# A change to a kernel

A Trainium2 kernel in raw Bass. Each change is traced through the code before it is run; then its result is given, and at the end why.

## The inputs

From the reference program:

~~~python
kernel_name = 'mk_gnn_resnorm_d4_gnn_r64_f388a5'
~~~

The reference program's inputs, by name, type and shape:

~~~text
x: float32 [50000, 256]
src: int32 [12500]
dst: int32 [12500]
edge_attr_64: float32 [12500, 64]
L0_gnn_W1: float32 [256, 8, 32]
L0_gnn_a_src1: float32 [8, 32]
L0_gnn_a_dst1: float32 [8, 32]
L0_gnn_b1: float32 [256]
L0_gnn_W2: float32 [256, 1, 256]
L0_gnn_a_src2: float32 [1, 256]
L0_gnn_a_dst2: float32 [1, 256]
L0_gnn_b2: float32 [256]
L1_gnn_Wq: float32 [256, 256]
L1_gnn_bq: float32 [256]
L1_gnn_Wk: float32 [256, 256]
L1_gnn_bk: float32 [256]
L1_gnn_Wv: float32 [256, 256]
L1_gnn_bv: float32 [256]
L2_gnn_W1: float32 [320, 256]
L2_gnn_b1: float32 [256]
L2_gnn_W2: float32 [256, 256]
L2_gnn_b2: float32 [256]
L2_gnn_Wg: float32 [320, 256]
L2_gnn_bg: float32 [256]
L2_gnn_gamma: float32 [256]
L2_gnn_beta: float32 [256]
L3_gnn_W_in: float32 [256, 256]
L3_gnn_b_in: float32 [256]
L3_gnn_W_out: float32 [256, 256]
L3_gnn_b_out: float32 [256]
~~~

## The kernel

This version passes the check below. Parts that the changes do not touch are left out, as marked.

~~~python
import itertools
from contextlib import ExitStack, contextmanager
import numpy as np
import concourse.bass as bass
from concourse import mybir
P = 128
F32 = mybir.dt.float32
I32 = mybir.dt.int32
ALU = mybir.AluOpType
ACT = mybir.ActivationFunctionType
AXX = mybir.AxisListType.X
BIG = 1e30
# ... lines 13 to 15 left out
class Stage:
    count = 0
    def __init__(self, nc):
        self.nc, self.sems, self.ctx = nc, [], ExitStack()
        Stage.count += 1
        self.tag = f"s{Stage.count}_"
    def __enter__(self):
        return self
    def sb(self, name, shape, dt=F32, n=None):
        if n is None:
            return self.ctx.enter_context(self.nc.sbuf_tensor(self.tag + name, shape, dt))
        return [self.ctx.enter_context(self.nc.sbuf_tensor(f"{self.tag}{name}{i}", shape, dt)) for i in range(n)]
    def ps(self, name, n):
        return [self.ctx.enter_context(self.nc.psum_tensor(f"{self.tag}{name}{i}", [P, 512], F32)) for i in range(n)]
    def sem(self, name, n=None):
        got = [self.nc.alloc_semaphore(self.tag + (name if n is None else f"{name}{i}")) for i in range(n or 1)]
        self.sems += got
        return got[0] if n is None else got
# ... lines 34 to 38 left out
def upto(sems, u, j, back=0, inc=1):
    n = len(sems)
    assert back <= n
    return sems[(u - back) % n], (j + 1 if u >= back else j + 0) * inc
class Chain:
    def __init__(self, eng, sem, per=None, turn=0):
        self.eng, self.sem, self.per = eng, sem, per
        self.base, self.k = (0 if per is None else turn * per), 0
# ... lines 47 to 49 left out
    def wait(self):
        self.eng.wait_ge(self.sem, self.base + self.k)
    def close(self):
        assert self.k == self.per, (self.k, self.per)
def heads(ap, h):
    return ap.rearrange("p (h j) -> p h j", h=h)
def col(ap, t):
    return ap[:, bass.ds(t, 1)]
def tile_of(tab, t):
    return tab[bass.ds(t, 1)].rearrange("o p d -> (o p) d")
class Net:
    def __init__(self, nc, a, ctx, edge_ctx):
        self.nc, self.a = nc, a
        self.N, self.D = a["x"].shape
        self.T = T = a["key_rows"].shape[0]
        self.R = R = T * P
        self.H, self.DE = 8, a["edge_attr_t"].shape[0]
        D, H = self.D, self.H
        self.C = C = D // P
        assert T % 4 == 0 and T <= P and C == 2 and self.N < OFF_TABLE
        dram = lambda name, shape, dt=F32: nc.dram_tensor(name, shape, dt).ap()
        self.proj_dst = dram("proj_dst", [T, P, D])
        self.out1 = dram("out1", [2 * R, D])
        self.x1 = dram("x1", [2 * R, D])
        self.x2 = dram("x2", [2 * R, D])
        self.msg = dram("msg", [T, P, D])
# ... lines 76 to 78 left out
        self.eq_tab = dram("eq_tab", [T, P, P])
        self.ends = dram("ends", [T, 2, D])
        self.rep = dram("rep", [self.N, 1], I32)
        sb = lambda name, shape, dt=F32: ctx.enter_context(nc.sbuf_tensor(name, shape, dt))
# ... lines 83 to 90 left out
        self.ident = sb("ident", [P, P])
        self.ones = sb("ones", [P, P])
        self.neg_half = sb("neg_half", [P, 8])
        self.index = sb("index", [P, T, 4], I32)
        self.upper = sb("upper", [T, T])
        self.table_row = sb("table_row", [P, T], I32)
        self.inv_deg = sb("inv_deg", [P, T])
        self.bound_row = sb("bound_row", [T, 1], I32)
        self.first_row = sb("first_row", [T, 1], I32)
        self.bound_node = sb("bound_node", [T, 1], I32)
# ... lines 101 to 108 stand in the diff
        self.w_m1 = sb("w_m1", [P, C, D])
        self.w_m1e = sb("w_m1e", [self.DE, D])
        self.w_g = sb("w_g", [P, C, D])
        self.w_ge = sb("w_ge", [self.DE + 1, D])
        self.w_m2 = sb("w_m2", [P, C, D])
        self.att2 = sb("att2", [P, 2, D])
        self.row_names = ["b_in"]
        self.rows1 = sb("rows1", [1, 1, D])
        self.key_in = sb("key_in", [P, T])
# ... lines 118 to 125 left out
        self.pen_last = sb("pen_last", [T, P])
        self.is_rep = sb("is_rep", [T, P])
        self.pos = sb("pos", [P, T])
# ... lines 129 to 144 stand in the diff
        self.diag = st.sb("seg_diag", [T, 2, H, T])
        self.ends = st.sb("seg_ends", [T, 2, H])
        self.cross = st.sb("seg_cross", [T, 2, H])
        self.ask = st.sem("seg_ask")
        self.got = st.sem("seg_got")
        self.bank = st.ps("seg_bank", 4)
        self.asked = 0
        self.given = 0
    def cross_pe(self, pe, n, is_max):
        T, net, nc, bank = self.T, self.net, self.net.nc, self.bank
# ... lines 155 to 172 left out
        T, net, nc, m = self.T, self.net, self.net.nc, n * P
        V = nc.vector
# ... lines 175 to 194 left out
    def max_dve(self, ch, tot, val, n):
        T, net, nc, m = self.T, self.net, self.net.nc, n * P
        V = nc.vector
# ... lines 198 to 210 left out
        half = (n + 1) // 2
# ... lines 212 to 226 left out
def setup(net):
    nc, a, T, D, H, C, N, R = net.nc, net.a, net.T, net.D, net.H, net.C, net.N, net.R
    with Stage(nc) as st:
# ... lines 230 to 237 left out
        prod = st.sb("prod", [P, D])
# ... lines 239 to 259 left out
        v_ready = st.sem("v_ready")
        v_used = st.sem("v_used")
# ... lines 262 to 268 stand in the diff
        loads = [
            (net.index[:, :, 0:2], a["index_cols"]), (key_in_i[:], a["key_in_cols"]), (key_int[:], a["key_rows"]),
            (net.w1x[:, :, 0:D], chunks(a["w1"])), (net.w1s[:, :, 0:D], chunks(a["w1"])), (net.w2[:], chunks(a["w2"])),
# ... lines 272 to 281 left out
        def _(sp):
            with nc.allow_non_contiguous_dma("three biases as columns, once"):
                for dst, src in loads:
                    sp.dma_start(dst, src).then_inc(loaded, 16)
# ... lines 286 to 334 left out
        def _(act):
            act.wait_ge(transposed, 1)
            for m in range(C):
                mv = nc.scalar.activation(w1t[:, m, :], bank[m][:, 0:D], ACT.Copy)
            mv.then_inc(w1t_ready, 1)
            act.wait_ge(transposed, 2)
            for c in range(C):
                mv = nc.scalar.activation(net.w12[:, c, :], bank[2 + c][:, 0:D], ACT.Copy)
            mv.then_inc(w12_ready, 1)
        @block.vector
        def _(dve):
# ... lines 346 to 379 left out
            for k in range(2):
                ch.wait()
                for c in range(C):
                    ch(V.tensor_copy(rep_col[:, c * P:(c + 1) * P], att_col[:, k, c:c + 1].broadcast_to([P, P])))
                ch.wait()
                dve.sem_inc(v_ready, 1)
# ... lines 386 to 391 stand in the diff
            ch(V.tensor_tensor(prod[:], prod[:], net.bc["b1"][:], ALU.mult))
            ch.wait()
            ch(V.tensor_reduce(net.b1_dot[:], prod[:], AXX, ALU.add))
# ... lines 395 to 454 left out
def ln_stats(net, dve, chain, j, S, ready, parts, var, slots=None):
    V = net.nc.vector
# ... lines 457 to 479 left out
    return net.nc.scalar.activation(out, x, ACT.Identity, bias=s[:, 12 + i:13 + i], scale=s[:, 20 + i:21 + i])
# ... lines 481 to 491 left out
def rows2(net, tab, t, i):
    return tab[bass.ds(t * P + i * net.R, P), :]
def keys_of(net, t):
    return net.a["key_out"][bass.ds(t, 1), :].broadcast_to([P, P])
# ... lines 496 to 498 left out
    G, POWERS, POWERED = 2, 4, 8
    def __init__(self, net, ctx, tag, units):
        nc = net.nc
        self.net, self.nc, self.D, self.C, self.N, self.tag, self.ctx = net, nc, net.D, net.C, net.N, tag, ctx
        self.rows = self.G * P
        self.units = units
        G, C, D = self.G, net.C, net.D
        self.U = self.sb("u", [P, G, D], 2)
# ... lines 507 to 510 left out
        self.S = self.sb("small", [P, 48], 2)
# ... lines 512 to 518 left out
    def sb(self, name, shape, n=None):
        if n is None:
            return self.ctx.enter_context(self.nc.sbuf_tensor(f"{self.tag}_{name}", shape, F32))
        return [self.ctx.enter_context(self.nc.sbuf_tensor(f"{self.tag}_{name}{i}", shape, F32)) for i in range(n)]
    def sem(self, name):
        return self.nc.alloc_semaphore(f"{self.tag}_{name}")
# ... lines 525 to 528 left out
    def past(eng, sem, value):
        if not isinstance(value, int) or value > 0:
            eng.wait_ge(sem, value)
    def transpose(self, pe, j, u):
        pe.wait_ge(self.x3_ready, j * 2 + (u + 1))
        self.past(pe, self.x3t_ready, j * 2 + u)
        for c in range(self.C):
            for g in range(self.G):
                mm = self.nc.tensor.transpose(self.tp[:, (2 * c + g) * P:(2 * c + g + 1) * P], self.X3[u][:, g, c * P:(c + 1) * P], self.net.ident[:])
        mm.then_inc(self.x3t_made, 1)
# ... lines 539 to 554 left out
        V, s = self.nc.vector, self.S[u]
# ... lines 556 to 559 left out
        V = self.nc.vector
        ch = Chain(dve, self.z_chain, 6, j * 2 + u)
# ... lines 562 to 570 left out
        V, s = self.nc.vector, self.S[u]
# ... lines 572 to 599 left out
        G, C, D = self.G, net.C, net.D
        self.XT = self.sb("xt", [P, C, G * P], 2)
        self.W = self.sb("w", [P, G, D], 2)
        self.HT = self.sb("ht", [P, C, G * P])
        self.xt_in = [self.sem(f"xt_loaded{u}") for u in range(2)]
        self.stored = [self.sem(f"stored{u}") for u in range(2)]
        self.ht_ready, self.out_made, self.w_made, self.w_ready, self.var5_ready, self.var5_eps, self.dev5, self.o_ready = (
            self.sem(n) for n in ("ht_ready", "out_made", "w_made", "w_ready", "var5_ready", "var5_eps", "dev5", "o_ready"))
        self.x3_free = self.w_made
    def banks(self, pr, tp, hd, op):
        self.pr, self.tp, self.hd, self.op = pr, tp, hd, op
# ... lines 611 to 614 left out
    def load(self, sp, j, u):
        self.past(sp, self.projected, j * 2 + (u - 1))
        row = self.first_row(j, u)
        sp.dma_start(self.XT[u][:], self.net.a["x_t"][:, bass.ds(row, self.rows)].rearrange("(c p) n -> p c n", p=P)).then_inc(self.xt_in[u], 16)
# ... lines 619 to 622 left out
        row = self.first_row(j, u)
# ... lines 624 to 669 left out
        V = self.nc.vector
# ... lines 671 to 674 left out
        V.tensor_tensor(self.W[u][:], self.W[u][:], self.net.bc["b_out"][:].unsqueeze(1).broadcast_to([P, self.G, self.D]), ALU.add).then_inc(self.w_ready, 1)
# ... lines 676 to 753 left out
        G, D = self.G, net.D
        self.X1 = self.sb("x1_rows", [P, G, D], 2)
        self.X2 = self.sb("x2_rows", [P, G, D], 2)
        self.H = self.sb("h_rows", [P, G, D], 2)
# ... lines 758 to 765 left out
        row = self.net.R + (2 * j + u) * self.rows
# ... lines 767 to 775 left out
        net, D = self.net, self.D
# ... lines 777 to 801 left out
        V, s = self.nc.vector, self.S[u]
# ... lines 803 to 806 left out
def project1(net):
    nc, a, D, C, T, H, R = net.nc, net.a, net.D, net.C, net.T, net.H, net.R
    NX, NH, AHEAD = 6, 4, 4
    with Stage(nc) as st:
        src = Sources(net, st.ctx)
        X = st.sb("a_x", [P, 2, D], n=NX)
        XT = st.sb("a_xt", [P, 4, P], n=2)
# ... lines 814 to 816 left out
        EQ = st.sb("a_equal", [P, P], n=NH)
        KI = st.sb("a_key_in", [P, T])
        got, k_in, hs_out, hd_out, eq_out = (st.sem(f"a_{n}", m) for n, m in (
            ("gathered", NX), ("keys_loaded", NH), ("hs_stored", NH), ("hd_stored", NH), ("equal_stored", NH)))
        tp_made, xt_ready, projected_d, projected_s, projected, hs_ready, hd_ready, eq_made, ki_ready = (st.sem(f"a_{n}") for n in (
            "transposed", "xt_ready", "projected_d", "projected_s", "projected", "hs_ready", "hd_ready", "equal_made", "key_in_ready"))
        hds, hss = (st.ps(f"a_ps_{n}", 2) for n in ("d", "s"))
        tps, prs = st.ps("a_ps", 2)
        src.banks(*st.ps("a_ps_rows", 2))
        TURNS = src.units + 5
        past = src.past
        block = st.ctx.enter_context(nc.Block())
        @block.sync
        def _(sp):
# ... lines 831 to 855 left out
            for n in range(NH):
                for done in (hs_out[n], hd_out[n], eq_out[n]):
                    sp.wait_ge(done, 16 * (T // NH))
            for u in range(2):
                for done in (src.x1_out[u], src.x2_out[u], src.h_out[u]):
                    sp.wait_ge(done, 16 * (src.units // 2))
        @block.gpsimd
        def _(gp):
            def get(t):
                if t < T:
                    past(gp, tp_made, t - NX + 1)
                    for i in range(2):
                        gather(net, X[t % NX][:, i, :], a["x"], net.index[:, t, i:i + 1]).then_inc(got[t % NX], 16)
# ... lines 869 to 879 left out
        def _(pe):
# ... lines 881 to 887 left out
            def project(t):
                if t < T:
                    hd, hs, xt = hds[t % 2], hss[t % 2], XT[t % 2]
# ... lines 891 to 901 stand in the diff
                    for c in range(C):
                        mm = nc.tensor.matmul(prs[:, t % 2 * D:(t % 2 + 1) * D], xt[:, c, :], net.w12[:, c, :], start=c == 0, stop=c == C - 1)
# ... lines 904 to 916 left out
        def _(act):
            def move_x(t):
                if t < T:
                    act.wait_ge(tp_made, t + 1)
                    past(act, projected, t - 1)
                    nc.scalar.activation(XT[t % 2][:].rearrange("p k e -> p (k e)"), tps[:, :], ACT.Copy).then_inc(xt_ready, 1)
            def move_hd(t):
                if t < T:
# ... lines 925 to 931 stand in the diff
                if v := src.at(j, u, 4):
                    src.silu_rows(act, *v)
# ... lines 934 to 946 left out
        def _(dve):
            V = nc.vector
            def move_hs(t):
                if t < T:
# ... lines 951 to 957 stand in the diff
                                        net.c12[:].unsqueeze(1).broadcast_to([P, 2, D]), ALU.add).then_inc(src.u_ready, 1)
            def equal(t):
                if t < T:
                    dve.wait_ge(k_in[t % NH], 16 * (t // NH + 1))
                    past(dve, eq_out[t % NH], 16 * (t // NH))
                    V.tensor_scalar(EQ[t % NH][:], KO[t % NH][:], KI[:, t:t + 1], None, ALU.is_equal).then_inc(eq_made, 1)
            V.tensor_copy(KI[:], net.key_in[:]).then_inc(ki_ready, 1)
# ... lines 965 to 985 left out
def softmax(net, layer):
    nc, T, H = net.nc, net.T, net.H
    n = 1 if layer == 2 else H
# ... lines 989 to 999 stand in the diff
        reps_out = st.sem("sm_reps_stored")
        srcs = [(L, h) for h in range(n)] + ([(S, h) for h in range(n)] if own else [])
        block = st.ctx.enter_context(nc.Block())
# ... lines 1003 to 1010 stand in the diff
                k_all = 2 * H if own else H
                for b in range(k_all // 4):
                    for k in range(4):
# ... lines 1014 to 1020 stand in the diff
            seg.cross_pe(pe, n, True)
            seg.cross_pe(pe, n, False)
            pe.wait_ge(w_ready, 1)
            for b in range(-(-len(srcs) // 4)):
                for i, (buf, h) in enumerate(srcs[4 * b:4 * b + 4]):
                    mm = nc.tensor.transpose(bank[b][:, i * T:(i + 1) * T], buf[:, h * P:(h + 1) * P], net.ident[0:T, 0:T])
                mm.then_inc(cols_ready, 1)
        @block.scalar
# ... lines 1029 to 1035 stand in the diff
                    dst = L if b < 2 else S
                    nc.scalar.activation(dst[:, (b % 2) * 4 * P:(b % 2 + 1) * 4 * P], bank[b][0:T, :], ACT.Copy).then_inc(rows_moved, 1)
            act.wait_ge(exp_ask, 1)
            if own:
                nc.scalar.activation(S[:, 0:m], S[:, 0:m], ACT.Exp)
            nc.scalar.activation(L[:, 0:m], L[:, 0:m], ACT.Exp).then_inc(exp_done, 1)
# ... lines 1042 to 1045 left out
        @block.vector
        def _(dve):
            V = nc.vector
# ... lines 1049 to 1057 stand in the diff
            else:
                dve.wait_ge(rows_moved, (2 * H if own else H) // 4)
            for buf in (L, S) if own else (L,):
# ... lines 1061 to 1096 left out
        if layer == 1:
            @block.gpsimd
            def _(gp):
                for t in range(T):
# ... lines 1101 to 1141 stand in the diff
    first(0)
# ... lines 1143 to 1230 stand in the diff
            ch(V.tensor_tensor(net.src_rep[:], net.src_rep[:], behind[:], ALU.subtract))
            ch.wait()
            ch(V.tensor_tensor(net.src_rep[:], net.src_rep[:], is_dst[:], ALU.mult))
            ch.wait()
# ... lines 1235 to 1240 stand in the diff
    with Stage(nc) as st:
        J = st.sb("c_junk", [P, D], n=2)
        got = st.sem("c_gathered", T // CHUNK)
        dot = st.sem("c_dot_ready")
        assert T % CHUNK == 0
        past = Unmet.past
        block = st.ctx.enter_context(nc.Block())
        @block.gpsimd
        def _(gp):
            for t in range(T):
                past(gp, dot, t - CHUNK + 1)
                gather(net, net.out1_src[:, t, :], net.out1, net.table_row[:, t:t + 1]).then_inc(got[t % CHUNK], 16)
        @block.vector
        def _(dve):
            for t in range(T):
                dve.wait_ge(got[t % CHUNK], 16 * (t // CHUNK + 1))
                past(dve, dot, t - 1)
                nc.vector.tensor_tensor_reduce(J[t % 2][:], net.out1_src[:, t, :], net.att2[:, 0, :], 1.0, 0.0, ALU.mult, ALU.add,
                                               net.dots2[:, 0, t:t + 1]).then_inc(dot, 1)
def gat2(net):
    nc, a, D, C, T, R = net.nc, net.a, net.D, net.C, net.T, net.R
    G, NB = 2, 3
    N = T // G
    with Stage(nc) as st:
        EQ = st.sb("d_equal", [P, G, P], n=NB)
        O = st.sb("d_out1", [P, G, D], n=NB)
        X = st.sb("d_x", [P, G, D], n=NB)
        A = st.sb("d_agg", [P, G, D], n=2)
        XT = st.sb("d_xt", [P, C, G * P], n=2)
        Y = st.sb("d_y", [P, G, D], n=3)
        S = st.sb("d_small", [P, 32], n=2)
        EF = st.sb("d_ends", [T, 2, D])
        eq_in, o_in, x_in = (st.sem(f"d_{n}", NB) for n in ("eq_loaded", "out1_loaded", "x_gathered"))
        ends_out, stored = (st.sem(f"d_{n}", m) for n, m in (("ends_stored", 2), ("x1_stored", 3)))
        (ends_in, scattered, cleared, weighted_ready, summed, agg_ready, b_ready, tp_made, xt_ready, projected, y_ready, chain, var, dev, shift, x1_ready) = (
            st.sem(f"d_{n}") for n in ("ends_loaded", "scattered", "x_cleared", "weighted", "summed", "agg_ready", "x_biased", "transposed", "xt_ready",
                                       "projected", "y_ready", "dve_chain", "var_ready", "dev_ready", "shift_ready", "x1_ready"))
        sums, tps, prs = (st.ps(f"d_ps_{n}", 2) for n in ("sums", "t", "p"))
        TURNS = N + 5
        past = Unmet.past
        tiles = lambda tab, k: tab[k * G * P:(k + 1) * G * P, :].rearrange("(g p) d -> p g d", p=P)
        two = lambda bank: bank[:, :].rearrange("p (g d) -> p g d", g=G)
        def rows(k):
            return (P, G) if k < N else (T, 1)
        block = st.ctx.enter_context(nc.Block())
        @block.sync
        def _(sp):
            def load(k):
                if k < N:
                    past(sp, summed, k - NB + 1)
                    sp.dma_start(EQ[k % NB][:], net.eq_tab[k * G:(k + 1) * G, :, :].rearrange("g p e -> p g e")).then_inc(eq_in[k % NB], 16)
                    past(sp, agg_ready, k - NB + 1)
                    sp.dma_start(O[k % NB][:], tiles(net.out1, k)).then_inc(o_in[k % NB], 16)
# ... lines 1294 to 1403 left out
            def weigh(k):
                if k < N:
                    dve.wait_ge(eq_in[k % NB], 16 * (k // NB + 1))
                    for g in range(G):
                        t = k * G + g
                        wt = V.tensor_scalar(EQ[k % NB][:, g, :], EQ[k % NB][:, g, :], net.scores[:, 0, t:t + 1], None, ALU.mult)
                    wt.then_inc(weighted_ready, 1)
# ... lines 1411 to 1456 left out
def project_qkv(net):
    nc, D, C, T, H = net.nc, net.D, net.C, net.T, net.H
    U, TURNS = 4, T // 4
    with Stage(nc) as st:
        X = st.sb("e_x", [P, 2, D], n=U)
        I = st.sb("e_i", [P, 2], I32, n=U)
        XT = st.sb("e_xt", [P, 4, P], n=2)
# ... lines 1464 to 1469 left out
        idx, got, tp, xt, pr, kv, qk, sc = (st.sem(f"e_{n}", U) for n in (
            "index_ready", "gathered", "transposed", "xt_ready", "projected", "kv_ready", "product_ready", "scored"))
        tps, qvs, kps = (st.ps(f"e_ps_{n}", 2) for n in ("t", "qv", "k"))
        block = st.ctx.enter_context(nc.Block())
        @block.sync
        def _(sp):
            for k, name in enumerate(("bq", "bv", "bk")):
                sp.dma_start(bias[:, k, :], net.a[name].partition_broadcast(P)).then_inc(bias_in, 16)
        @block.gpsimd
        def _(gp):
            with gp.Fori(0, TURNS) as j:
                for u in range(U):
                    hold(net, gp, *upto(tp, u, j, back=U))
                    nc.gpsimd.tensor_copy(I[u][:, 0:1], col(net.table_row, j * U + u)).then_inc(idx[u], 1)
                    nc.gpsimd.tensor_copy(I[u][:, 1:2], col(net.dst_row, j * U + u)).then_inc(idx[u], 1)
                    hold(net, gp, *upto(idx, u, j, inc=2))
                    for i in range(2):
                        gather(net, X[u][:, i, :], net.x1, I[u][:, i:i + 1]).then_inc(got[u], 16)
# ... lines 1488 to 1506 left out
            def turn(j, more):
                for u in range(U):
                    if more or u + 1 < U:
                        transposes(*following(U, j, u))
                    project(j, u)
# ... lines 1512 to 1524 left out
            def turn(j, more):
                for u in range(U):
                    if more or u + 1 < U:
                        move(*following(U, j, u))
                    keys_values(j, u)
# ... lines 1530 to 1550 left out
    nc, D, T, R, H = net.nc, net.D, net.T, net.R, net.H
    G, NB = 2, 4
    N = T // G
    with Stage(nc) as st:
        EQ = st.sb("f_equal", [P, G, P], n=NB)
        X = st.sb("f_x", [P, G, D], n=NB)
        M = st.sb("f_messages", [P, G, D], n=2)
        Y = st.sb("f_y", [P, G, D], n=4)
        S = st.sb("f_small", [P, 32], n=2)
        EF = st.sb("f_ends", [T, 2, D])
        eq_in, x_in = (st.sem(f"f_{n}", NB) for n in ("eq_loaded", "x_loaded"))
        ends_out, stored = (st.sem(f"f_{n}", m) for n, m in (("ends_stored", 2), ("x2_stored", 4)))
        ends_in, scattered, msg_ready, summed, y_ready, chain, var, dev, shift, x2_ready = (st.sem(f"f_{n}") for n in (
            "ends_loaded", "scattered", "messages_ready", "summed", "y_ready", "dve_chain", "var_ready", "dev_ready", "shift_ready", "x2_ready"))
        sums = st.ps("f_sums", 2)
        TURNS = N + 3
        past = Unmet.past
        tiles = lambda tab, k: tab[k * G * P:(k + 1) * G * P, :].rearrange("(g p) d -> p g d", p=P)
        two = lambda bank: bank[:, :].rearrange("p (g d) -> p g d", g=G)
        def rows(k):
            return (P, G) if k < N else (T, 1)
        block = st.ctx.enter_context(nc.Block())
        @block.sync
        def _(sp):
            def load(k):
                if k < N:
                    past(sp, summed, k - NB + 1)
                    sp.dma_start(EQ[k % NB][:], net.eq_tab[k * G:(k + 1) * G, :, :].rearrange("g p e -> p g e")).then_inc(eq_in[k % NB], 16)
                    past(sp, y_ready, k - NB + 1)
                    sp.dma_start(X[k % NB][:], tiles(net.x1, k)).then_inc(x_in[k % NB], 16)
# ... lines 1581 to 1628 left out
        def _(act):
            for k in range(N + 1):
                p, w = rows(k)
                act.wait_ge(shift, k + 1)
                if k < N:
                    act.wait_ge(ends_out[k % 2], 16 * (k // 2 + 1))
                for g in range(w):
                    mv = nc.scalar.activation(Y[k % 4][0:p, g, :], Y[k % 4][0:p, g, :], ACT.Identity, bias=S[k % 2][0:p, 22 + g:23 + g],
                                              scale=S[k % 2][0:p, 20 + g:21 + g])
                mv.then_inc(x2_ready, 1)
# ... lines 1639 to 1676 left out
def mlp(net):
    nc, a, D, C, T, R, DE = net.nc, net.a, net.D, net.C, net.T, net.R, net.DE
    G, NB = 2, 3
    N = T // G
    with Stage(nc) as st:
# ... lines 1682 to 1685 left out
        XT = st.sb("g_xt", [P, C, G * P], n=2)
# ... lines 1687 to 1719 left out
            def load(k):
                if k < N:
                    past(sp, gate_made, k - NB + 1)
                    sp.dma_start(A[k % NB][0:DE, :], a["edge_attr_t"][:, k * G * P:(k + 1) * G * P]).then_inc(attr_in[k % NB], 16)
                    past(sp, summed, k - NB + 1)
                    sp.dma_start(EQ[k % NB][:], net.eq_tab[k * G:(k + 1) * G, :, :].rearrange("g p e -> p g e")).then_inc(eq_in[k % NB], 16)
                    past(sp, b_ready, k - NB + 1)
                    past(sp, y_ready, k - NB + 1)
                    sp.dma_start(X2[k % NB][:], tiles(net.x2, k)).then_inc(x2_in[k % NB], 16)
# ... lines 1729 to 2029 left out
def diffuse(net):
    nc, D, T, R = net.nc, net.D, net.T, net.R
    tabs = [net.h, net.h2]
    NM, NY, AHEAD, CHUNK = 10, 5, 8, 10
# ... lines 2034 to 2138 left out
        def _(act):
            for c in range(T // CHUNK):
                act.dma_start(acc[:, c * CHUNK:(c + 1) * CHUNK, :],
                              net.h[c * CHUNK * P:(c + 1) * CHUNK * P, :].rearrange("(t p) d -> p t d", p=P)).then_inc(acc_in[c], 16)
            for c in range(4):
                rows = slice(R + c * (R // 4), R + (c + 1) * (R // 4))
                act.dma_start(net.h2[rows, :], net.h[rows, :]).then_inc(copied, 16)
            for i in range(TURNS):
                dn.turn_act(act, i // 2, i % 2)
# ... lines 2148 to 2174 left out
def output(net, tab):
# ... lines 2176 to 2178 left out
    with Stage(nc) as st:
        A = st.sb("j_a", [P, G, D], n=NB)
        X = st.sb("j_x", [P, G, D], n=NB)
        XT = st.sb("j_xt", [P, C, G * P], n=2)
# ... lines 2183 to 2196 left out
        def _(sp):
            def load(k):
                if k < U:
                    past(sp, tp_made, k - NB + 1)
                    sp.dma_start(A[k % NB][:], tiles(tab, k)).then_inc(a_in[k % NB], 16)
                    past(sp, y_ready, k - NB + 1)
                    sp.dma_start(X[k % NB][:], tiles(net.x3.rearrange("t p d -> (t p) d"), k)).then_inc(x_in[k % NB], 16)
            for k in range(U):
                load(k)
        @block.gpsimd
        def _(gp):
# ... lines 2208 to 2211 left out
            def write(k):
                if 0 <= k < U:
                    gp.wait_ge(o_ready, k + 1)
                    for g in range(G):
                        nc.gpsimd.indirect_dma_start(a["out"], bass.IndirectOffsetOnAxis(net.index[:, k * G + g, 2:3], 0), Y[k % 4][:, g, :], None,
                                                     bounds_check=N - 1, oob_is_err=False).then_inc(written[k % 4], 16)
# ... lines 2218 to 2244 left out
        def _(act):
# ... lines 2246 to 2257 left out
            def norm(k):
                if 0 <= k < U:
# ... lines 2260 to 2262 left out
                    nm.then_inc(o_ready, 1)
# ... lines 2264 to 2268 left out
        def _(dve):
            V = nc.vector
            def bias(k):
                if 0 <= k < U:
                    dve.wait_ge(x_in[k % NB], 16 * (k // NB + 1))
                    V.tensor_tensor(X[k % NB][:], X[k % NB][:], net.bc["b_out"][:].unsqueeze(1).broadcast_to([P, G, D]), ALU.add).then_inc(b_ready, 1)
            def join(k):
                if 0 <= k < U:
                    dve.wait_ge(projected, k + 1)
                    dve.wait_ge(b_ready, k + 1)
                    past(dve, written[k % 4], 16 * G * (k // 4))
                    V.tensor_tensor(Y[k % 4][:], two(prs[k % 2]), X[k % NB][:], ALU.add).then_inc(y_ready, 1)
# ... lines 2281 to 2289 left out
def build(nc, a):
    with ExitStack() as ctx:
# ... lines 2292 to 2305 stand in the diff
            mlp(net)
        tab = diffuse(net)
        output(net, tab)
def layouts(x, src, dst, edge_attr):
# ... lines 2310 to 2313 left out
    tiles = lambda v, fill: np.concatenate([v, np.full(pad, fill, v.dtype)]).reshape(T, P - 1)
    key = tiles(dst, N)
    before = np.concatenate([np.full((1, 1), -1, dst.dtype), key[:-1, -1:]])
    behind = np.concatenate([key[1:, :1], np.full((1, 1), -1, dst.dtype)])
    slot = lambda v: np.concatenate([v[:, :1], v], axis=1)
    index = np.stack([slot(tiles(src, 0)).T, slot(tiles(dst, 0)).T], axis=2)
# ... lines 2320 to 2355 left out
~~~

## The check

Each version is built for the chip and then run in the instruction-level simulator with its race detector on. The run must end, and the outputs must be finite and agree with the reference within bounds. A version can fail by a data race, a semaphore race, a deadlock, NaN or inf, wrong values, a read of memory that it has not written, or a refusal by the build. The simulator fills memory that was never written with NaN and refuses most reads of bytes that still belong to an earlier tile. The race detector takes semaphore waits and drains, with what follows from them, as order. Queue order serves between TensorE's matmuls and transposes, except in the row-tile case below; on another engine it does not order a compute instruction's write after an earlier compute instruction's read, whatever the distance. It also counts as data races, when nothing orders them, two engines on one PSUM bank and 32-partition quadrant, reads included; two matmuls from different row tiles of one tiling mode into one bank and quadrant; and two Pool instructions in which different Q7 cores both read or both write the same 16 partitions, the cores being counted from each operand's start partition. A wait on an engine's compute instruction covers its earlier compute instructions. Most reads of SBUF or PSUM bytes last written under another tensor's name are refused, padding included.

## Change 1, to the kernel above

~~~diff
--- before.py
+++ after.py
@@ -101,8 +101,8 @@
         self.real = sb("real", [P, 1])
         sb = lambda name, shape, dt=F32: edge_ctx.enter_context(nc.sbuf_tensor(name, shape, dt))
         self.bc.update({n: sb(f"{n}_bc", [P, D]) for n in self.bc_names[3:]})
-        self.w1x = sb("w1x", [P, C, D + 2 * H])
-        self.w1s = sb("w1s", [P, C, D + H])
+        self.w1x = sb("w1x", [P, C, D + 4 * H])
+        self.w1s = sb("w1s", [P, C, D + 3 * H])
         self.w2 = sb("w2", [P, C, D])
         self.w_qv = sb("w_qv", [P, C, 2 * D])
         self.w_k = sb("w_k", [P, C, D])
@@ -129,16 +129,15 @@
         self.rep_i = sb("rep_i", [P, T], I32)
         self.dst_row = sb("dst_row", [P, T], I32)
         self.src_rep = sb("src_rep", [P, T])
-        self.dots2 = sb("dots2", [P, 3, T])
+        self.dots2 = sb("dots2", [P, 5, T])
         self.b1_dot = sb("b1_dot", [P, 1])
-        self.scores = sb("scores", [P, 3 * H, T])
         self.passed = nc.alloc_semaphore("waits_passed")
 def hold(net, eng, sem, value):
     eng.wait_ge(sem, value)
     eng.sem_inc(net.passed, 1)
 class Segments:
-    def __init__(self, net, st):
-        T, H = net.T, net.H
+    def __init__(self, net, st, H):
+        T = net.T
         self.net, self.T = net, T
         self.fwd = st.sb("seg_fwd", [T, H * P])
         self.bwd = st.sb("seg_bwd", [T, H * P])
@@ -262,7 +261,7 @@
         diag_ready = st.sem("diag_ready")
         rows_ready = st.sem("rows_ready")
         cols_ready = st.sem("cols_ready")
-        seg = Segments(net, st)
+        seg = Segments(net, st, H)
         bank = st.ps("setup_bank", 4)
         block = st.ctx.enter_context(nc.Block())
         chunks = lambda ap: ap.rearrange("(c p) d -> p c d", p=P)
@@ -386,6 +385,14 @@
                 dve.wait_ge(folded, k + 2)
                 V.tensor_copy(net.att2[:, k, :], bank[1][:, 0:D]).then_inc(v_used, 1)
             dve.wait_ge(v_used, 2)
+            for c in range(C):
+                for k in range(2):
+                    ch.wait()
+                    ch(V.tensor_tensor(prod[:], net.w1s[:, c, 0:D], net.att2[:, 1 - k, :], ALU.mult))
+                    ch.wait()
+                    ch(V.tensor_reduce(net.w1s[:, c, D + (k + 1) * H:D + (k + 2) * H], heads(prod[:], H), AXX, ALU.add))
+                ch.wait()
+                ch(V.tensor_copy(net.w1x[:, c, D + 2 * H:D + 4 * H], net.w1s[:, c, D + H:D + 3 * H]))
             ch.wait()
             ch(V.tensor_tensor(prod[:], net.att2[:, 0, :], net.att2[:, 1, :], ALU.add))
             ch.wait()
@@ -891,11 +898,11 @@
                     pe.wait_ge(xt_ready, t + 1)
                     past(pe, hd_ready, t - 1)
                     for c in range(C):
-                        mm = nc.tensor.matmul(hd[:, 0:D + 2 * H], xt[:, 2 + c, :], net.w1x[:, c, 0:D + 2 * H], start=c == 0, stop=c == C - 1)
+                        mm = nc.tensor.matmul(hd[:, 0:D + 4 * H], xt[:, 2 + c, :], net.w1x[:, c, :], start=c == 0, stop=c == C - 1)
                     mm.then_inc(projected_d, 1)
                     past(pe, hs_ready, t - 1)
                     for c in range(C):
-                        mm = nc.tensor.matmul(hs[:, 0:D + H], xt[:, c, :], net.w1s[:, c, :], start=c == 0, stop=c == C - 1)
+                        mm = nc.tensor.matmul(hs[:, 0:D + 3 * H], xt[:, c, :], net.w1s[:, c, :], start=c == 0, stop=c == C - 1)
                     mm.then_inc(projected_s, 1)
                     if t % 2 == 0:
                         past(pe, src.u_ready, t // 2)
@@ -925,7 +932,7 @@
                     act.wait_ge(projected_d, t + 1)
                     past(act, hd_out[t % NH], 16 * (t // NH))
                     nc.scalar.activation(HD[t % NH][:], hds[t % 2][:, 0:D], ACT.Copy)
-                    nc.scalar.activation(net.scores[:, 0:2 * H, t], hds[t % 2][:, D:D + 2 * H], ACT.Copy).then_inc(hd_ready, 1)
+                    nc.scalar.activation(net.scores[:, 0:4 * H, t], hds[t % 2][:, D:D + 4 * H], ACT.Copy).then_inc(hd_ready, 1)
             move_x(0)
             for i in range(TURNS):
                 j, u = i // 2, i % 2
@@ -951,7 +958,7 @@
                     dve.wait_ge(projected_s, t + 1)
                     past(dve, hs_out[t % NH], 16 * (t // NH))
                     V.tensor_copy(HS[t % NH][:], hss[t % 2][:, 0:D])
-                    V.tensor_copy(net.scores[:, 2 * H:3 * H, t], hss[t % 2][:, D:D + H]).then_inc(hs_ready, 1)
+                    V.tensor_copy(net.scores[:, 4 * H:7 * H, t], hss[t % 2][:, D:D + 3 * H]).then_inc(hs_ready, 1)
                     if t % 2:
                         dve.wait_ge(projected, t + 1)
                         V.tensor_tensor(src.U[t // 2 % 2][:], prs[:, :].rearrange("p (g d) -> p g d", g=2),
@@ -989,11 +996,12 @@
     own = layer != 3
     m = n * P
     with Stage(nc) as st:
-        L = st.sb("sm_logits", [T, H * P])
-        S = st.sb("sm_own", [T, H * P])
-        W = st.sb("sm_work", [T, H * P])
-        dots = st.sb("sm_dots", [T, 3 * P])
-        seg = Segments(net, st)
+        wide = max(n, 2)
+        L = st.sb("sm_logits", [T, wide * P])
+        S = st.sb("sm_own", [T, wide * P])
+        W = st.sb("sm_work", [T, wide * P])
+        dots = st.sb("sm_dots", [T, 5 * P])
+        seg = Segments(net, st, wide)
         bank = st.ps("sm_bank", 4)
         rows_ready, rows_moved, exp_ask, exp_done, w_ready, cols_ready, chain = (st.sem(f"sm_{x}") for x in (
             "rows_ready", "rows_moved", "exp_ask", "exp_done", "weights_ready", "cols_ready", "dve_chain"))
@@ -1003,8 +1011,8 @@
         @block.tensor
         def _(pe):
             if layer == 2:
-                for k in range(3):
-                    mm = nc.tensor.transpose(bank[0][0:T, k * P:(k + 1) * P], net.dots2[:, k, :], net.ident[:])
+                for k in range(5):
+                    mm = nc.tensor.transpose(bank[k // 4][0:T, k % 4 * P:(k % 4 + 1) * P], net.dots2[:, k, :], net.ident[:])
                 mm.then_inc(rows_ready, 1)
                 seg.cross_pe(pe, 2, False)
             else:
@@ -1014,7 +1022,7 @@
                         row, out = 4 * b + k, bank[b][0:T, k * P:(k + 1) * P]
                         if layer == 1 and row < H:
                             nc.tensor.matmul(out, net.scores[:, row, :], net.ident[:], start=True, stop=False)
-                            mm = nc.tensor.matmul(out, net.scores[:, 2 * H + row, :], net.ident[:], start=False, stop=True)
+                            mm = nc.tensor.matmul(out, net.scores[:, 4 * H + row, :], net.ident[:], start=False, stop=True)
                         else:
                             mm = nc.tensor.transpose(out, net.scores[:, row, :], net.ident[:])
                     mm.then_inc(rows_ready, 1)
@@ -1029,7 +1037,8 @@
         def _(act):
             if layer == 2:
                 act.wait_ge(rows_ready, 1)
-                nc.scalar.activation(dots[:], bank[0][0:T, 0:3 * P], ACT.Copy).then_inc(rows_moved, 1)
+                nc.scalar.activation(dots[:, 0:4 * P], bank[0][0:T, :], ACT.Copy)
+                nc.scalar.activation(dots[:, 4 * P:5 * P], bank[1][0:T, 0:P], ACT.Copy).then_inc(rows_moved, 1)
             else:
                 for b in range((2 * H if own else H) // 4):
                     act.wait_ge(rows_ready, b + 1)
@@ -1049,9 +1058,9 @@
             ch = Chain(dve, chain)
             if layer == 2:
                 dve.wait_ge(rows_moved, 1)
-                for k in (1, 2):
-                    ch(V.tensor_tensor(dots[:, k * P:(k + 1) * P], dots[:, k * P:(k + 1) * P], net.is_rep[:], ALU.mult))
                 seg.sum_dve(ch, W, dots[:, P:3 * P], 2)
+                ch.wait()
+                ch(V.tensor_tensor(W[:, 0:2 * P], W[:, 0:2 * P], dots[:, 3 * P:5 * P], ALU.add))
                 ch.wait()
                 ch(V.scalar_tensor_tensor(L[:, 0:P], dots[:, 0:P], net.b1_dot[0:T, :], W[:, 0:P], ALU.add, ALU.add))
                 ch(V.scalar_tensor_tensor(S[:, 0:P], W[:, 0:P], net.b1_dot[0:T, :], W[:, P:2 * P], ALU.add, ALU.add))
@@ -1101,41 +1110,6 @@
                     nc.gpsimd.indirect_dma_start(net.rep, bass.IndirectOffsetOnAxis(net.index[:, t, 2:3], 0), net.index[:, t, 3:4], None,
                                                  bounds_check=net.N - 1, oob_is_err=False).then_inc(reps_out, 16)
                 gp.wait_ge(reps_out, 16 * T)
-class Tiles:
-    def __init__(self, net, st, n):
-        self.net, self.n, self.w = net, n, net.D // 2
-        self.keys = st.sb("keys_out", [P, P], I32, n=n)
-        self.eq = st.sb("equal", [P, P], n=n)
-        self.msg = st.sb("messages", [P, net.D], n=n)
-        assert n * self.w <= 512
-        self.pair = st.ctx.enter_context(net.nc.psum_tensor(st.tag + "sum_banks", [P, 2, 512], F32))
-        self.summed = [st.sem(f"summed_{s}_", n) for s in range(2)]
-        self.msg_ready = [st.sem(f"msg_ready_{s}_", n) for s in range(2)]
-        self.first_carry = st.sem("first_carry")
-    def half(self, s, u, rows=P):
-        return self.pair[0:rows, s, u * self.w:(u + 1) * self.w]
-    def total(self, u):
-        return self.pair[:, :, u * self.w:(u + 1) * self.w]
-    def halves(self, ap):
-        return ap.rearrange("p (s w) -> p s w", s=2)
-    def start(self, dve):
-        for s in range(2):
-            self.net.nc.vector.memset(self.half(s, self.n - 1, 1), 0.0).then_inc(self.first_carry, 1)
-        dve.wait_ge(self.first_carry, 2)
-    def equal(self, dve, u, j):
-        net = self.net
-        dve.wait_ge(*upto(self.summed[1], u, j, back=self.n))
-        return net.nc.vector.tensor_scalar(self.eq[u][:], self.keys[u][:], col(net.key_in, j * self.n + u), None, ALU.is_equal)
-    def carry(self, dve, u, j):
-        for s in range(2):
-            dve.wait_ge(*upto(self.summed[s], u, j, back=1))
-            self.net.nc.vector.tensor_copy(self.msg[u][0:1, s * self.w:(s + 1) * self.w],
-                                           self.half(s, (u - 1) % self.n, 1)).then_inc(self.msg_ready[s][u], 1)
-    def sum_pe(self, pe, u, j):
-        for s in range(2):
-            pe.wait_ge(*upto(self.msg_ready[s], u, j))
-            self.net.nc.tensor.matmul(self.half(s, u), self.eq[u][:], self.msg[u][:, s * self.w:(s + 1) * self.w],
-                                      start=True, stop=True).then_inc(self.summed[s][u], 1)
 def following(n, j, u):
     return (j, u + 1) if u + 1 < n else (j + 1, 0)
 def turns_ahead(eng, turns, first, turn):
@@ -1143,88 +1117,110 @@
     with eng.Fori(0, turns - 1) as j:
         turn(j, True)
     turn(turns - 1, False)
-def weighted(net, out, x, k, n, t):
-    return net.nc.vector.tensor_tensor(heads(out, n), heads(x, n),
-                                       net.scores[:, k:k + n, bass.ds(t, 1)].broadcast_to([P, n, net.D // n]), ALU.mult)
 def gat1(net):
-    nc, a, D, T, H = net.nc, net.a, net.D, net.T, net.H
-    U, TURNS = 4, T // 4
+    nc, D, T, R, H = net.nc, net.D, net.T, net.R, net.H
+    G, NB = 2, 4
+    N = T // G
     with Stage(nc) as st:
-        ti = Tiles(net, st, n=U)
-        X = st.sb("b_x", [P, 2, D], n=U)
-        A = st.sb("b_own", [P, D], n=U)
-        O = st.sb("b_out", [P, D], n=U)
-        J = st.sb("b_junk", [P, 2, D], n=U)
-        d2 = st.sb("b_dots", [P, 2], n=U)
-        x_in, k_in, wx, aux, o_dst, dots, done, stored = (st.sem(f"b_{n}", U) for n in (
-            "x_loaded", "keys_loaded", "weighted", "own_weighted", "out_ready", "dots_ready", "tile_done", "stored"))
+        EQ = st.sb("b_equal", [P, G, P], n=NB)
+        X = st.sb("b_x", [P, G, 2, D], n=NB)
+        M = st.sb("b_messages", [P, G, 2, D], n=2)
+        O = st.sb("b_out", [P, G, D], n=3)
+        EF = st.sb("b_ends", [T, 2, D])
+        prod = st.sb("b_products", [P, 2, H, T])
         is_dst = st.sb("b_is_dst", [P, T])
         behind = st.sb("b_behind", [P, T])
-        reps_in, rows = st.sem("b_reps_loaded"), st.sem("b_rows_chain")
+        eq_in, x_in = (st.sem(f"b_{n}", NB) for n in ("eq_loaded", "x_loaded"))
+        ends_out, stored = (st.sem(f"b_{n}", m) for n, m in (("ends_stored", 3), ("out1_stored", 3)))
+        ends_in, scattered, msg_ready, summed, o_ready, reps_in, rows_chain, dots_chain = (st.sem(f"b_{n}") for n in (
+            "ends_loaded", "scattered", "messages_ready", "summed", "out1_ready", "reps_loaded", "rows_chain", "dots_chain"))
+        sums = st.ps("b_sums", 2)
+        past = Unmet.past
+        two = lambda bank: bank[:, :].rearrange("p (g d) -> p g d", g=G)
+        tiles = lambda tab, k: tab[k * G * P:(k + 1) * G * P, :].rearrange("(g p) d -> p g d", p=P)
         block = st.ctx.enter_context(nc.Block())
+        @block.sync
+        def _(sp):
+            def load(k):
+                if k < N:
+                    past(sp, summed, k - NB + 1)
+                    sp.dma_start(EQ[k % NB][:], net.eq_tab[k * G:(k + 1) * G, :, :].rearrange("g p e -> p g e")).then_inc(eq_in[k % NB], 16)
+                    past(sp, msg_ready, k - NB + 1)
+                    sp.dma_start(X[k % NB][:, :, 0, :], tiles(net.out1[R:2 * R, :], k)).then_inc(x_in[k % NB], 16)
+                    sp.dma_start(X[k % NB][:, :, 1, :], net.proj_dst[k * G:(k + 1) * G, :, :].rearrange("g p d -> p g d")).then_inc(x_in[k % NB], 16)
+            for k in range(N):
+                load(k)
+        @block.scalar
+        def _(act):
+            for k in range(N):
+                act.wait_ge(o_ready, k + 1)
+                act.dma_start(net.ends[k * G:(k + 1) * G, :, :].rearrange("g r d -> r g d"), O[k % 3][0:2, :, :]).then_inc(ends_out[k % 3], 16)
+                act.dma_start(tiles(net.out1, k), O[k % 3][:]).then_inc(stored[k % 3], 16)
+            for u in range(3):
+                act.wait_ge(ends_out[u], 16 * len(range(u, N, 3)))
+            act.dma_start(EF[:], net.ends[:, :, :]).then_inc(ends_in, 16)
         @block.gpsimd
         def _(gp):
             for t in range(T):
                 gather(net, net.rep_i[:, t:t + 1], net.rep, net.index[:, t, 0:1]).then_inc(reps_in, 16)
-        @block.sync
-        def _(sp):
-            def load(j, u):
-                sp.wait_ge(*upto(aux, u, j, back=U))
-                sp.dma_start(X[u][:, 0, :], rows2(net, net.out1, j * U + u, 1)).then_inc(x_in[u], 16)
-                sp.dma_start(X[u][:, 1, :], tile_of(net.proj_dst, j * U + u)).then_inc(x_in[u], 16)
-                sp.dma_start(ti.keys[u][:], keys_of(net, j * U + u)).then_inc(k_in[u], 16)
-            with sp.Fori(0, TURNS) as j:
-                for u in range(U):
-                    load(j, u)
-        @block.scalar
-        def _(act):
-            with act.Fori(0, TURNS) as j:
-                for u in range(U):
-                    act.wait_ge(*upto(o_dst, u, j))
-                    act.dma_start(rows2(net, net.out1, j * U + u, 0), O[u][:]).then_inc(stored[u], 16)
-            for u in range(U):
-                act.wait_ge(stored[u], 16 * TURNS)
+            gp.wait_ge(o_ready, N + 1)
+            for u in range(3):
+                gp.wait_ge(stored[u], 16 * len(range(u, N, 3)))
+            for k, index in enumerate((net.bound_row, net.first_row)):
+                nc.gpsimd.indirect_dma_start(net.out1, bass.IndirectOffsetOnAxis(index[:, 0:1], 0), O[N % 3][0:T, 0, :], None,
+                                             bounds_check=2 * R - 1, oob_is_err=False).then_inc(scattered, 16)
+                gp.wait_ge(scattered, 16 * (k + 1))
         @block.tensor
         def _(pe):
-            with pe.Fori(0, TURNS) as j:
-                for u in range(U):
-                    ti.sum_pe(pe, u, j)
+            for k in range(N + 1):
+                past(pe, o_ready, k - 1)
+                if k == N:
+                    pe.wait_ge(ends_in, 16)
+                    nc.tensor.matmul(sums[k % 2][0:T, 0:D], net.upper[:], EF[:, 0, :], start=True, stop=True).then_inc(summed, 1)
+                else:
+                    pe.wait_ge(eq_in[k % NB], 16 * (k // NB + 1))
+                    pe.wait_ge(msg_ready, k + 1)
+                    for g in range(G):
+                        mm = nc.tensor.matmul(sums[k % 2][:, g * D:(g + 1) * D], EQ[k % NB][:, g, :], M[k % 2][:, g, 0, :], start=True, stop=True)
+                    mm.then_inc(summed, 1)
         @block.vector
         def _(dve):
             V = nc.vector
-            ti.start(dve)
-            def messages(j):
-                for u in range(U):
-                    t = j * U + u
-                    dve.wait_ge(*upto(k_in, u, j, inc=16))
-                    ti.equal(dve, u, j)
-                    dve.wait_ge(*upto(x_in, u, j, inc=32))
-                    weighted(net, ti.msg[u][:], X[u][:, 0, :], 0, H, t).then_inc(wx[u], 1)
-                    dve.wait_ge(*upto(o_dst, u, j, back=U))
-                    weighted(net, A[u][:], X[u][:, 1, :], H, H, t).then_inc(aux[u], 1)
-                    dve.wait_ge(*upto(wx, u, j))
-                    ti.carry(dve, u, j)
-            def turn(j, more):
-                dve.wait_ge(*upto(ti.summed[1], U - 1, j))
-                for u in range(U):
-                    dve.wait_ge(*upto(aux, u, j))
-                    dve.wait_ge(*upto(stored, u, j, back=U, inc=16))
-                    V.tensor_tensor(ti.halves(O[u][:]), ti.total(u), ti.halves(A[u][:]), ALU.add).then_inc(o_dst[u], 1)
-                if more:
-                    messages(j + 1)
-                for u in range(U):
-                    t = j * U + u
-                    dve.wait_ge(*upto(o_dst, u, j))
-                    for k in range(2):
-                        V.tensor_tensor_reduce(J[u][:, k, :], O[u][:], net.att2[:, 1 - k, :], 1.0, 0.0, ALU.mult, ALU.add,
-                                               d2[u][:, k:k + 1]).then_inc(dots[u], 1)
-                    dve.wait_ge(*upto(dots, u, j, inc=2))
-                    V.tensor_copy(net.dots2[:, 1:3, bass.ds(t, 1)], d2[u][:].unsqueeze(2)).then_inc(done[u], 1)
-            turns_ahead(dve, TURNS, messages, turn)
-            ch = Chain(dve, rows)
+            def weigh(k):
+                if k < N:
+                    dve.wait_ge(x_in[k % NB], 32 * (k // NB + 1))
+                    past(dve, o_ready, k - 1)
+                    for g in range(G):
+                        t = k * G + g
+                        wt = V.tensor_tensor(heads(M[k % 2][:, g, :, :].rearrange("p a d -> p (a d)"), 2 * H),
+                                             heads(X[k % NB][:, g, :, :].rearrange("p a d -> p (a d)"), 2 * H),
+                                             net.scores[:, 0:2 * H, t:t + 1].broadcast_to([P, 2 * H, D // H]), ALU.mult)
+                    wt.then_inc(msg_ready, 1)
+            def join(k):
+                if 0 <= k <= N:
+                    dve.wait_ge(summed, k + 1)
+                    past(dve, stored[k % 3], 16 * (k // 3))
+                    past(dve, ends_out[k % 3], 16 * (k // 3))
+                    if k == N:
+                        V.tensor_tensor(O[k % 3][0:T, 0, :], sums[k % 2][0:T, 0:D], EF[:, 1, :], ALU.add).then_inc(o_ready, 1)
+                    else:
+                        V.tensor_tensor(O[k % 3][:], two(sums[k % 2]), M[k % 2][:, :, 1, :], ALU.add).then_inc(o_ready, 1)
+            weigh(0)
+            dots = Chain(dve, dots_chain)
+            for i, (w, at) in enumerate(((0, 5 * H), (H, 2 * H))):
+                dots.wait()
+                dots(V.tensor_tensor(prod[:], net.scores[:, at:at + 2 * H, :].rearrange("p (k h) t -> p k h t", k=2),
+                                     net.scores[:, w:w + H, :].unsqueeze(1).broadcast_to([P, 2, H, T]), ALU.mult))
+                dots.wait()
+                dots(V.tensor_reduce(net.dots2[:, 1 + 2 * i:3 + 2 * i, :], prod[:].rearrange("p k h t -> p k t h"), AXX, ALU.add))
+            for i in range(1, N):
+                weigh(i)
+                join(i - 1)
+            join(N - 1)
+            ch = Chain(dve, rows_chain)
             dve.wait_ge(reps_in, 16 * T)
             ch(V.tensor_copy(net.src_rep[:], net.rep_i[:]))
-            ch(V.tensor_scalar(behind[:], net.pos[:], float(net.R), None, ALU.add))
+            ch(V.tensor_scalar(behind[:], net.pos[:], float(R), None, ALU.add))
             ch.wait()
             ch(V.tensor_scalar(is_dst[:], net.src_rep[:], 0.0, None, ALU.is_ge))
             ch.wait()
@@ -1235,6 +1231,7 @@
             ch(V.tensor_tensor(net.src_rep[:], net.src_rep[:], behind[:], ALU.add))
             ch.wait()
             ch(V.tensor_copy(net.table_row[:], net.src_rep[:]))
+            join(N)
 def gather_out1(net):
     nc, D, T = net.nc, net.D, net.T
     CHUNK = 10
@@ -2292,14 +2289,15 @@
         with ExitStack() as edge_ctx:
             net = Net(nc, a, ctx, edge_ctx)
             setup(net)
-            project1(net)
-            softmax(net, 1)
-            gat1(net)
-            with nc.sbuf_tensor("out1_src", [P, net.T, net.D], F32) as net.out1_src:
+            with nc.sbuf_tensor("scores_1", [P, 7 * net.H, net.T], F32) as net.scores:
+                project1(net)
+                softmax(net, 1)
+                gat1(net)
+            with nc.sbuf_tensor("scores_2", [P, 2, net.T], F32) as net.scores, nc.sbuf_tensor("out1_src", [P, net.T, net.D], F32) as net.out1_src:
                 gather_out1(net)
                 softmax(net, 2)
                 gat2(net)
-            with nc.sbuf_tensor("v_edge", [P, net.T, net.D], F32) as net.v_edge:
+            with nc.sbuf_tensor("scores_3", [P, net.H, net.T], F32) as net.scores, nc.sbuf_tensor("v_edge", [P, net.T, net.D], F32) as net.v_edge:
                 project_qkv(net)
                 softmax(net, 3)
                 attend(net)
~~~

### Trace

1. The hunks in order.
 - `Net`: `w1x` grows to D+4H columns and `w1s` to D+3H. `dots2` has 5 rows. The common `scores` tensor goes, and `Segments` takes a width H.
 - `setup`: a DVE loop fills `w1s` columns D+H..D+3H and copies them to `w1x` D+2H..D+4H, using `prod`.
 - `project1`: wider matmuls into `hd` and `hs`. The score copies go to rows 0..4H (ACT) and 4H..7H (DVE).
 - `softmax`: buffers of width `wide`, 5 transposes over `bank[0]` and `bank[1]`, two ACT moves, the `is_rep` product dropped, an add of `dots[:, 3P:5P]`.
 - `Tiles` and `weighted` go.
 - `gat1` is rewritten: loaded `eq_tab`, pairs of tiles, carries through `net.ends`, a scatter by `bound_row` and `first_row`.
 - `build`: three scoped `scores` tensors.

2. Setup loop. Does the first `prod` write meet an earlier reader or an unwritten `att2`? `dve.wait_ge(v_used, 2)` covers both copies into `att2`. For c=0, k=0: wait, multiply, wait, reduce into 264..272. For k=1: wait, multiply, wait, reduce into 272..280. Then a wait and a copy of 264..280 into `w1x` 272..288. The next c begins with a wait, and the old `ch.wait()` follows the last copy. RAW and WAR on `prod` are both closed. The source `w1s[:, c, 0:D]` is filled by the `loads` list. The DVE's wait on `loaded` is in lines left out.

3. Widths. `hd` writes 256+32=288 fp32 columns and `hs` 280; both fit one 512-column bank. `w1x[:, c, :]` is read whole, and 272..288 is the new part, written in step 2. ACT writes score rows 0..31 and DVE rows 32..55, which are disjoint. `scores_1` has 56 rows, so the last row is 55.

4. Index meaning. Layer 1 adds row `4 * H + row`, the first H columns behind `hs`, which is the old 2H block. In gat1, `(0, 5 * H)` pairs edge weights with rows 40..55, and `(H, 2 * H)` pairs own weights with rows 16..31. Both blocks use `att2[:, 1 - k]`, as the removed `tensor_tensor_reduce` did. Since out1 is linear in the messages, the segment sum of rows 1 and 2 plus own rows 3 and 4 equals the old products. `b1_dot` keeps its role, so the algebra agrees.

5. Can dropping `is_rep` double count? It was needed when each slot carried the whole node's product. Now each slot carries only its own edge's share. The zeroing of slot 0's weight would sit in left-out softmax lines. gat2 already multiplies `eq_tab` by `net.scores[:, 0, t:t+1]` with the same carry structure. For own weights, `EF[:, 0, :]` needs none at slot 0. The deciding lines are left out for both; nothing printed makes layer 1 differ.

6. Softmax, layer 2. `wide` = 2, so L, S, W and the segment buffers hold 256 columns, and n=2 sums need 256. Transposes k=0..3 fill `bank[0]`, and k=4 fills `bank[1]` columns 0..127. One `rows_ready` on the last covers all of them. ACT moves 512 then 128 columns, and its increment on the second covers the first. Later PE writes to `bank[0]` follow `w_ready`, which follows `rows_moved`. The new add has a chain wait on each side. Its source is 3P..5P of a 5P buffer.

7. gat1 loads. `EQ[k % 4]` waits for `summed` at k-3, after matmul k-4. X waits for `msg_ready` at k-3, after `weigh(k-4)`. k=0..3 need no wait, and k=4 waits for 1. The two X DMAs share one semaphore, but the reader waits for the full 32*(k//4+1), and the next pair is issued only after that reader finished. The Trainium skill's DMA page warns of early fills on a shared semaphore; here only the complete count is used.

8. gat1 M, O and PSUM. `weigh(2)` waits for `o_ready` 1, meaning `join(0)` is done; `join(0)` had waited for `summed` 1, so both readers of M[0] are closed. PE at k=2 waits for `o_ready` 1 before writing sums[0]. A middle trip k=7 waits for 6, which is `join(5)`, the reader of sums[1]. PE at k writes one bank while DVE reads the other. Two `start=True` matmuls per bank clear only bits, and neither accumulates later. `join` reads M after `summed`, which followed `msg_ready`, so the DVE's own write is visible.

9. Is there a cycle? DVE runs weigh(0), dots, weigh(1), join(0), weigh(2). weigh(i) needs join(i-2), already issued. PE i needs weigh(i) and join(i-2). join(3) needs the store of trip 0, which needs only `o_ready` 1. No cycle appears. The rows chain waits for gathers that Pool issues before it waits for `o_ready` N+1, and `join(N)` comes after. This also closes.

10. The tail. ACT waits for every `ends_out[u]`, then loads EF; PE waits for 16 on `ends_in`; `join(N)` waits for `summed` N+1, so EF row 1 is landed too. O[N%3] has N//3 earlier stores, exactly what `join(N)` waits for on both semaphores. Pool waits for `o_ready` N+1 and all stores before scattering into out1, and the second scatter waits for the first. The DRAM overwrite is ordered.

11. Do partial rows in out1 hurt later reads? The scatter writes the first row and the bound row. gat2 loads whole tiles of out1, yet its own ends use row 1, and `table_row` already indexes x1, which gat2 leaves under the same scatter. The row scheme matches.

12. Operands. `weigh` uses [P,16,32] with a broadcast last dimension. The product's free dimensions are 2, 8, T with a zero step on the first. The reduction reads k, t, h and reduces h into [P,2,T]. All start on partition 0 in SBUF, so no quadrant mismatch arises. `upper` [T,T] by EF [T,256] is legal.

13. Scoped scores. `scores_2` has two rows for srcs L and S, written by softmax before gat2, and `scores_3` has H rows. The wide tensor does not coexist with `out1_src` (1 KiB per tile and partition), and both later tensors are smaller than the old 3H rows. Layer 1 pays 4H more rows; the total cannot be formed.

14. Weighing: the riskiest new access is EF and the O[N%3] scatter, closed by the `ends_out` waits, `ends_in` through `summed`, and `stored`. What remains is the unseen slot-0 zeroing, for which wrong values would be the failure. The forecast is a pass.

Verdict before the run: it passes the check (chance of passing: 80 in 100).

### Result

The version passed the check. It also gave the right result on a Trainium2 chip.

## Why change 1 passed

A near version failed with a semaphore race:

~~~text
SemaphoreRace: DVE (I-9711) waits for semaphore $132 s4_b_ends_stored0 >= 16, which can be met by Activation (I-8955) (incremented it to 16) and also by Activation (I-8961) (incremented it to 32): on hardware the wait may pass after either.
~~~

From that version to this one:

~~~diff
--- before.py
+++ after.py
@@ -1132,5 +1132,5 @@
         behind = st.sb("b_behind", [P, T])
         eq_in, x_in = (st.sem(f"b_{n}", NB) for n in ("eq_loaded", "x_loaded"))
-        ends_out, stored = (st.sem(f"b_{n}", m) for n, m in (("ends_stored", 2), ("out1_stored", 3)))
+        ends_out, stored = (st.sem(f"b_{n}", m) for n, m in (("ends_stored", 3), ("out1_stored", 3)))
         ends_in, scattered, msg_ready, summed, o_ready, reps_in, rows_chain, dots_chain = (st.sem(f"b_{n}") for n in (
             "ends_loaded", "scattered", "messages_ready", "summed", "out1_ready", "reps_loaded", "rows_chain", "dots_chain"))
@@ -1155,8 +1155,8 @@
             for k in range(N):
                 act.wait_ge(o_ready, k + 1)
-                act.dma_start(net.ends[k * G:(k + 1) * G, :, :].rearrange("g r d -> r g d"), O[k % 3][0:2, :, :]).then_inc(ends_out[k % 2], 16)
+                act.dma_start(net.ends[k * G:(k + 1) * G, :, :].rearrange("g r d -> r g d"), O[k % 3][0:2, :, :]).then_inc(ends_out[k % 3], 16)
                 act.dma_start(tiles(net.out1, k), O[k % 3][:]).then_inc(stored[k % 3], 16)
-            for u in range(2):
-                act.wait_ge(ends_out[u], 16 * (N // 2))
+            for u in range(3):
+                act.wait_ge(ends_out[u], 16 * len(range(u, N, 3)))
             act.dma_start(EF[:], net.ends[:, :, :]).then_inc(ends_in, 16)
         @block.gpsimd
@@ -1201,5 +1201,5 @@
                     dve.wait_ge(summed, k + 1)
                     past(dve, stored[k % 3], 16 * (k // 3))
-                    past(dve, ends_out[(k - 3) % 2], 16 * ((k - 3) // 2 + 1))
+                    past(dve, ends_out[k % 3], 16 * (k // 3))
                     if k == N:
                         V.tensor_tensor(O[k % 3][0:T, 0, :], sums[k % 2][0:T, 0:D], EF[:, 1, :], ALU.add).then_inc(o_ready, 1)
~~~

The place that could most easily have broken is the reuse of `O[k % 3]` in `join`, guarded against the `net.ends` DMA that reads it. `join(3)` waits `past(dve, ends_out[k % 3], 16 * (k // 3))`, that is `ends_out[0] >= 16`. Only trips 0 and 3 increment that semaphore early. ACT issues trip 3 after `act.wait_ge(o_ready, k + 1)`, so after `join(3)` itself. Exactly one DMA can meet the wait.

The near version kept three buffers but two semaphores. `join(3)` waited for `ends_out[(k - 3) % 2]`, again number 0 at 16, while trip 2 also incremented number 0 and needed only `o_ready` 3, from `join(2)`. The message names two Activation increments, to 16 and to 32, likely trips 0 and 2.

The rule is the message's (one wait, two increments that can meet it). The Trainium skill's page on DMA bandwidth and descriptors agrees: two DMAs in flight on one semaphore can fill the count early. By that page each two-row DMA on the ACT queue likely uses 2 engines and posts 14 at once. Trips 0 and 2 would then give 28 before either has landed, so this wait alone would not show that trip 0 had finished reading `O[0]`. `join(3)` also waits for `stored[0]`, whose DMA follows trip 0's `net.ends` DMA on the same queue, so an actual overwrite on the chip is not shown (not run on a chip).

At the end, trips k < N with k % 3 == N % 3 number N // 3, which matches `join(N)`.

The trace in hindsight. Step 10 comes nearest to the deciding place: its count of N//3 stores on both semaphores is right, and it ties the last write of O to `ends_out`. It checks the total only, not whether another trip can supply the same 16. Step 7 applies that early-fill test to `x_in`, and step 9 notes that `join(3)` needs trip 0's store, but neither asks it of `ends_out`. That is the point on which the near version failed.

Step 5 rests on left-out softmax lines for the slot-0 weights, step 11 partly on left-out gat2 lines, and step 2 on a left-out wait for `loaded`. The pass settles these for the tested inputs, and the space total left open in step 13.

To carry over. When a rewritten loop rotates buffers by one modulus and DMA completion semaphores by another, list for each wait every DMA that may already be in flight on that semaphore. A right final total does not show that the intended DMA met the wait.
